# A change to a kernel

A Trainium2 kernel in raw Bass. Each change is traced through the code before it is run; then its result is given, and at the end why.

## The inputs

From the reference program:

~~~python
kernel_name = 'mk_vit_tower_postln_d1_tok_img1024_r4_32d1c8'
~~~

The reference program's inputs, by name, type and shape:

~~~text
x: float32 [16, 3, 96, 96]
L0_tok_ln1_w: float32 [768]
L0_tok_W: float32 [256, 768]
L0_tok_ln2_w: float32 [256]
L0_attn_Wq: float32 [2048, 256]
L0_attn_Wk: float32 [2048, 256]
L0_attn_Wv: float32 [2048, 256]
L0_attn_Wo: float32 [256, 2048]
L0_attn_lambda_q1: float32 [8, 128]
L0_attn_lambda_k1: float32 [8, 128]
L0_attn_lambda_q2: float32 [8, 128]
L0_attn_lambda_k2: float32 [8, 128]
L0_attn_rms_scale: float32 [256]
L0_ffn_Wg: float32 [256, 8]
L0_ffn_W1: float32 [8, 256, 352]
L0_ffn_W2: float32 [8, 256, 352]
L0_ffn_W3: float32 [8, 352, 256]
L0_ffn_Ws1: float32 [256, 704]
L0_ffn_Ws2: float32 [256, 704]
L0_ffn_Ws3: float32 [704, 256]
~~~

## The kernel

This version passes the check below. Parts that the changes do not touch are left out, as marked.

~~~python
from contextlib import ExitStack
import concourse.bass as bass
from concourse import mybir
F32 = mybir.dt.float32
F32R = mybir.dt.float32r
U32 = mybir.dt.uint32
ACT = mybir.ActivationFunctionType
ALU = mybir.AluOpType
AX_X = mybir.AxisListType.X
P = 128
IMAGES = 16
IMG_TOK = 36
TOK = IMAGES * IMG_TOK
TILES = 5
TROWS = [min(P, TOK - P * t) for t in range(TILES)]
D = 256
DC = D // P
PATCH = 768
KC = PATCH // P
HEADS = 8
HALF = TOK // 2
GRP = 2 * IMG_TOK
GRPS = HALF // GRP
UNITS = 2 * HEADS
EXPERTS = 8
SHARED0 = 64
CHUNKS = 28
SHARED_CHUNKS = 6
EPS = 1e-5
# ... lines 30 to 32 left out
def build(nc, x, tokw, consts, pe_tab, g2, wqk, wv, wo, ident_d, masks, wg, s12, s3, w12, w3, out):
    ctx = ExitStack()
    with ctx:
        def sb(name, shape, dt=F32):
            return ctx.enter_context(nc.sbuf_tensor(name, shape, dt))
        def sem(name):
            return ctx.enter_context(nc.semaphore(name))
        region = sb("region", [P, TILES * PATCH])
        xr = region[:, :].rearrange("p (t f) -> p t f", t=TILES)
        xg_raw = region[0:GRP, 0:2 * GRPS * D].rearrange("p (g d) -> p g d", d=D)
# ... lines 43 to 45 left out
        h2T = [split_region[:, i * DC * TOK:(i + 1) * DC * TOK].rearrange("p (k n) -> p k n", k=DC) for i in range(2)]
# ... lines 47 to 51 left out
        tw = sb("tw", [P, KC, D])
        tws = [sb(f"tws{i}", [P, KC, D], F32R) for i in range(2)]
        cst = sb("cst", [P, KC + 2 + 4 * HEADS])
        gam1 = cst[:, 0:KC]
        rms = cst[:, KC:KC + 2]
        lam4 = cst[:, KC + 2:KC + 2 + 4 * HEADS].rearrange("p (i j h) -> p i j h", i=2, j=2)
        ident = sb("ident", [P, P])
        ones = sb("ones", [P, P])
        pet = sb("pet", [P, TILES, D])
        g2b = sb("g2b", [P, D])
        mask_raw = sb("mask_raw", [2, GRP + HALF])
        mask = sb("mask", [2, GRP + HALF], F32R)
        bns = sb("bns", [P, TILES, 2, 6])
        mv = sb("mv", [P, TILES, 2])
        rstd = sb("rstd", [P, TILES])
        mhalf = sb("mhalf", [P, TILES])
        h = sb("h", [P, TILES, D])
        hT = [sb(f"hT{i}", [P, DC, TOK], F32R) for i in range(2)]
        xg = [sb(f"xg{i}", [GRP, 2 * GRPS, D], F32R) for i in range(2)]
        lprod = sb("lprod", [P, 2 * HEADS])
        lexp = sb("lexp", [P, 2 * HEADS])
        nlam = sb("nlam", [P, HEADS])
        qk_raw = sb("qk_raw", [P, 2, 4 * D])
        v_raw = sb("v_raw", [P, 2, 2 * D])
        o_raw = sb("o_raw", [P, 2, 2 * D])
        qks = [sb(f"qks{i}", [P, 2, 4 * D], F32R) for i in range(2)]
# ... lines 78 to 92 left out
        wgr = sb("wgr", [P, DC, EXPERTS])
        wgs = [sb(f"wgs{i}", [P, DC, EXPERTS], F32R) for i in range(2)]
# ... lines 95 to 99 left out
        prb = sb("prb", [P, TILES, 4])
        gate = sb("gate", [P, 2, TILES, EXPERTS])
        gateT = sb("gateT", [EXPERTS, TOK])
# ... lines 103 to 109 left out
        ps = ctx.enter_context(nc.psum_tensor("ps", [P, 8, 512], F32))
        h_dram = nc.dram_tensor("h_scratch", (TOK, D), F32, kind="Internal").ap()
        g_dram = nc.dram_tensor("gate_scratch", (EXPERTS * 11, TOK), F32, kind="Internal").ap()
        ld_const = sem("ld_const")
        ld_mask = sem("ld_mask")
        ld_tw = sem("ld_tw")
        h_stored = sem("h_stored")
        ld_xg = sem("ld_xg")
        g_stored = sem("g_stored")
# ... lines 119 to 125 stand in the diff
        dve_t = sem("dve_t")
        pe_z = sem("pe_z")
        stat2 = sem("stat2")
        h_part = sem("h_part")
        h_ready = sem("h_ready")
        pe_ht = sem("pe_ht")
        act_ht = sem("act_ht")
        dve_ht = sem("dve_ht")
        tw_scaled = sem("tw_scaled")
        tw_hi = sem("tw_hi")
        tw_lo = sem("tw_lo")
        xg_hi = sem("xg_hi")
        xg_lo = sem("xg_lo")
        lam_prod = sem("lam_prod")
        pe_lam = sem("pe_lam")
        lam_exp = sem("lam_exp")
        lam_part = sem("lam_part")
        lam_ready = sem("lam_ready")
        mask_ready = sem("mask_ready")
        wg_split = sem("wg_split")
# ... lines 146 to 173 left out
        hi_qk = sem("hi_qk")
        lo_qk = sem("lo_qk")
        hi_v = sem("hi_v")
        lo_v = sem("lo_v")
# ... lines 178 to 184 stand in the diff
        dve_h2t = sem("dve_h2t")
        pe_route = sem("pe_route")
        dve_small = sem("dve_small")
        act_small = sem("act_small")
        gate_ready = sem("gate_ready")
        pe_gt = sem("pe_gt")
        gt_ready = sem("gt_ready")
# ... lines 192 to 196 left out
        act_sil = sem("act_sil")
        pool_gate = sem("pool_gate")
        dve_h = sem("dve_h")
# ... lines 200 to 205 left out
        stat4 = sem("stat4")
# ... lines 207 to 209 left out
        ld_qk = [sem(f"ld_qk{i}") for i in range(2)]
# ... lines 211 to 216 left out
        def tcols(t):
            return slice(P * t, P * t + TROWS[t])
        def up_rows(c):
            return SHARED0 if c == 0 else P
        @block.sync
        def _(sp):
# ... lines 223 to 230 stand in the diff
            sp.dma_start(pet[:, 0:4, :], pe_tab[0:512, :].rearrange("(t p) d -> p t d", p=P)).then_inc(ld_const, 16)
            sp.dma_start(pet[0:64, 4, :], pe_tab[512:TOK, :]).then_inc(ld_const, 16)
            sp.dma_start(wgr[:], wg).then_inc(ld_const, 16)
            sp.dma_start(mask_raw[:], masks).then_inc(ld_mask, 16)
            sp.dma_start(qk_raw[:, 1, :], wqk[1, :, :]).then_inc(ld_qk[1], 16)
# ... lines 236 to 238 left out
            for t in range(TILES):
                sp.wait_ge(h_ready, t + 1)
# ... lines 241 to 247 left out
            def head_pair(i):
                for r in range(2):
                    hd = 2 + 2 * i + r
                    sp.wait_ge(lo_qk, 2 * i + r + 1)
                    sp.dma_start(qk_raw[:, r, :], wqk[bass.ds(hd, 1), :, :].rearrange("a p n -> p (a n)")).then_inc(ld_qk[r], 16)
                    sp.wait_ge(lo_v, 2 * i + r + 1)
                    sp.dma_start(v_raw[:, r, :], wv[bass.ds(hd, 1), :, :].rearrange("a p n -> p (a n)")).then_inc(ld_v[r], 16)
                    sp.wait_ge(lo_o, 2 * i + r + 1)
                    sp.dma_start(o_raw[:, r, :], wo[bass.ds(hd, 1), :, :].rearrange("a p n -> p (a n)")).then_inc(ld_o[r], 16)
            with sp.Fori(0, HEADS // 2 - 1) as i:
                head_pair(i)
            sp.wait_ge(gt_ready, 1)
            sp.dma_start(g_dram.rearrange("(e k) n -> e k n", k=11),
                         gateT[:, :].unsqueeze(1).broadcast_to([EXPERTS, 11, TOK])).then_inc(g_stored, 16)
            def load_gate(i, r):
                for b in range(4):
                    sp.dma_start(gates[32 * b:32 * b + 32, r, :],
                                 g_dram[bass.ds(4 * i + b, 1), :].broadcast_to([32, TOK])).then_inc(ld_g[r], 16)
            def load_w(c, r):
                sp.wait_ge(lo_12, c - 1)
                sp.dma_start(r12[:, r, :, :, :], w12[bass.ds(c - 1, 1), :, :].rearrange("a p n -> p (a n)")).then_inc(ld_12[r], 16)
                sp.wait_ge(lo_3, c - 1)
                sp.dma_start(r3[:, r, :], w3[bass.ds(c - 1, 1), :, :].rearrange("a p n -> p (a n)")).then_inc(ld_3[r], 16)
            load_w(2, 0)
            sp.wait_ge(g_stored, 16)
            for r in range(4):
                load_gate(r, r)
            load_w(3, 1)
            for c in range(4, 10):
                load_w(c, c % 2)
            def gate_rest(c, r4):
                sp.wait_ge(pool_gate, 2 * (c - 4 - SHARED_CHUNKS) + 2)
                load_gate(c - SHARED_CHUNKS, r4)
                load_w(c, r4 % 2)
# ... lines 282 to 286 left out
            for t in range(TILES):
                sp.wait_ge(y_done, t + 1)
                sp.dma_start(out[P * t:P * t + TROWS[t], :], h[0:TROWS[t], t, :]).then_inc(out_stored, 16)
            sp.wait_ge(out_stored, 16 * TILES)
        def mm3(o, lhs, rhs, first, last):
            nc.tensor.matmul(o, lhs[0], rhs[0], start=first, stop=False)
            nc.tensor.matmul(o, lhs[0], rhs[1], start=False, stop=False)
# ... lines 294 to 300 stand in the diff
                if t >= 2:
                    pe.wait_ge(dve_t, 2 * (t - 1))
                for k in range(KC):
                    l = nc.tensor.transpose(ps[:, 2 * (t % 2) + k // 3, P * (k % 3):P * (k % 3) + n],
                                            xr[0:n, t, P * k:P * k + P], ident[0:n, 0:n])
                    if k % 3 == 2:
                        l.then_inc(pe_t, 1)
            def token_product(t):
# ... lines 309 to 315 stand in the diff
                    l = mm3(ps[0:n, 4 + t % 2, 0:D], [a[:, k, tcols(t)] for a in xT], [a[:, k, :] for a in tws],
                            k == 0, k == KC - 1)
                l.then_inc(pe_z, 1)
            def h_transposes(t):
                n = TROWS[t]
                pe.wait_ge(h_ready, t + 1)
                if t >= 2:
                    pe.wait_ge(dve_ht, t - 1)
# ... lines 324 to 346 stand in the diff
                    else:
# ... lines 348 to 354 left out
            def scores(u, it):
# ... lines 356 to 414 left out
            def output_tiles(hd, it, tiles):
                for t in tiles:
# ... lines 417 to 427 left out
                    for k in range(DC):
# ... lines 429 to 434 stand in the diff
                    project(s + 1, it, 1)
                if 1 <= s <= UNITS:
                    attn_transpose(s, it)
                if s + 1 < UNITS:
# ... lines 439 to 449 left out
                if 1 <= s <= UNITS:
# ... lines 451 to 457 stand in the diff
                    step(4 + r, i)
            for s in range(12, 19):
                step(s)
            pe.wait_ge(dve_f, 5 * HEADS)
            for t in range(TILES):
# ... lines 463 to 466 left out
                for k in range(DC):
# ... lines 468 to 479 stand in the diff
                if v % 2 == 0:
                    pe.wait_ge(lo_12, c + 1 + 2 * it)
                if v >= 2:
                    pe.wait_ge(act_sil, v - 1 + 4 * it)
                for i in range(2):
                    if v >= 2 and i == 1:
                        pe.wait_ge(dve_h, v - 1 + 4 * it)
                    for k in range(DC):
                        l = mm3(ps[0:m, 2 * (v % 2) + i, 0:HALF], [a[:, cs, i, k, 0:m] for a in w12s],
                                [a[:, k, cols] for a in h2T], k == 0, k == DC - 1)
                    l.then_inc(pe_up, 1)
            def down(v, it=0):
                c, cs, m = v // 2, (v // 2) % 2, up_rows(v // 2)
                if v % 2 == 0:
                    pe.wait_ge(lo_3, c + 1 + 2 * it)
                pe.wait_ge(dve_hl, v + 1 + 4 * it)
                for k in range(DC):
                    l = mm3(ps[:, 4 + 2 * (v % 2) + k, 0:HALF], [a[0:m, cs, P * k:P * k + P] for a in w3s],
                            [a[0:m, v % 2, :] for a in hh], c == 0, c == CHUNKS - 1)
# ... lines 499 to 515 stand in the diff
                    down(4 + r, i)
            for v in range(52, 56):
                if v + 2 < 2 * CHUNKS:
                    up(v + 2)
# ... lines 520 to 529 left out
        def _(act):
            def copy(o, i, scale=1.0):
# ... lines 532 to 539 stand in the diff
                    act.wait_ge(pe_t, 2 * t + b + 1)
                    copy(xT[0][:, 3 * b:3 * b + 3, tcols(t)],
                         ps[:, 2 * (t % 2) + b, 0:384].rearrange("p (k n) -> p k n", k=3)[:, :, 0:n]).then_inc(act_t, 1)
            def h_hi(t):
                n = TROWS[t]
# ... lines 545 to 557 stand in the diff
            def step(s, it=0):
                if s + 1 < UNITS:
                    proj_hi(s + 1, it, 0)
                    proj_hi(s + 1, it, 1)
                if 1 <= s <= UNITS:
                    act.wait_ge(pe_pt, s + 4 * it)
                    copy(aT[0][:], ps[0:GRP, 6, 0:HALF]).then_inc(act_pt, 1)
# ... lines 565 to 570 left out
                if 1 <= s <= UNITS:
                    u = s - 1
                    for k in range(DC):
                        act.wait_ge(pe_ax, 2 * u + k + 1 + 8 * it)
                        copy(axT[0][:, k, :], ps[:, k, 0:HALF]).then_inc(act_ax, 1)
                    for e in range(DC):
                        act.wait_ge(pe_o, 2 * u + e + 1 + 8 * it)
                        copy(oT[0][:, (u // 2) % 2, e, HALF * (u % 2):HALF * (u % 2) + HALF], ps[:, 2 + e, 0:HALF],
                             rms[:, e:e + 1]).then_inc(act_hi, 1)
                        if u >= 1 and e == 0:
                            act.wait_ge(pool_sq, u + 4 * it)
# ... lines 582 to 588 stand in the diff
                if s % 2 == 0 and s < UNITS:
# ... lines 590 to 593 left out
                    copy(vs[0][:, hd % 2, :], v_raw[:, hd % 2, :]).then_inc(hi_v, 1)
                    if hd >= 2:
# ... lines 596 to 602 stand in the diff
                    step(4 + r, i)
            for s in range(12, 17):
                step(s)
            for t in range(TILES):
                n = TROWS[t]
# ... lines 608 to 615 stand in the diff
                if v >= 2:
                    act.wait_ge(dve_h, v - 1 + 4 * it)
                nc.scalar.activation(sil[0:m, v % 2, :], ps[0:m, 2 * (v % 2), 0:HALF], ACT.Silu).then_inc(act_sil, 1)
            def hidden_hi(v, it=0):
                m = up_rows(v // 2)
                act.wait_ge(dve_h, v + 1 + 4 * it)
# ... lines 622 to 636 stand in the diff
        @block.vector
        def _(dve):
            V = nc.vector
            V.memset(mhalf[:], -0.5)
            V.memset(ones[:], 1.0)
            V.memset(logit[:], 0.0)
            V.memset(ms[:], 1.0)
# ... lines 644 to 654 stand in the diff
                for b in range(2):
                    l = V.bn_stats(bns[0:n, t, b, :], xr[0:n, t, 384 * b:384 * b + 384])
                l.then_inc(stat1, 1)
                dve.wait_ge(stat1, 2 * t + 1)
# ... lines 659 to 665 stand in the diff
                n = TROWS[t]
                for b in range(2):
                    dve.wait_ge(act_t, 2 * t + b + 1)
                    c = slice(3 * b, 3 * b + 3)
                    V.tensor_tensor(xT[1][:, c, tcols(t)],
                                    ps[:, 2 * (t % 2) + b, 0:384].rearrange("p (k n) -> p k n", k=3)[:, :, 0:n],
                                    xT[0][:, c, tcols(t)].bitcast(F32), ALU.subtract).then_inc(dve_t, 1)
# ... lines 673 to 692 stand in the diff
                V.tensor_tensor(hT[1][:, :, tcols(t)],
                                ps[:, 6 + t % 2, 0:D].rearrange("p (k n) -> p k n", k=DC)[:, :, 0:n],
# ... lines 695 to 729 stand in the diff
                return a[:, :].rearrange("p (j g) -> p j g", j=2)
# ... lines 731 to 734 left out
            def subtract_max(u, it):
# ... lines 736 to 738 left out
                for j in range(2):
# ... lines 740 to 753 stand in the diff
                V.tensor_tensor(qkT[1][:, j, :], ps[:, j, 0:HALF], qkT[0][:, j, :].bitcast(F32),
                                ALU.subtract).then_inc(dve_q, 1)
            def add_tiles(hd, it, tiles):
                for t in tiles:
                    n = TROWS[t]
                    if t == 0:
                        dve.wait_ge(pool_rinv, hd + 1 + 2 * it)
                        if hd >= 1:
                            dve.wait_ge(dve_f, 5 * hd + 10 * it)
                    dve.wait_ge(pe_f, 5 * hd + t + 1 + 10 * it)
                    V.scalar_tensor_tensor(h[0:n, t, :], ps[0:n, (6, 7, 6, 7, 6)[t], 0:D], rinv[0:n, t:t + 1], h[0:n, t, :],
                                           ALU.mult, ALU.add).then_inc(dve_f, 1)
            def step(s, it=0):
# ... lines 767 to 779 left out
                if s % 2 == 1 and s >= 3:
# ... lines 781 to 786 left out
                    V.tensor_scalar(ms[0:64, 4:5], ps[0:64, 7, 4:5], c / D, EPS * c, ALU.mult, ALU.add).then_inc(dve_stat, 1)
                if 1 <= s <= UNITS:
                    for k in range(DC):
# ... lines 790 to 802 stand in the diff
                    for e in range(DC):
                        dve.wait_ge(act_o, 2 * u + e + 1 + 8 * it)
# ... lines 805 to 811 stand in the diff
                    step(4 + r, i)
            def split12_hi(c, it=0):
                m = up_rows(c)
                if c >= 2:
                    dve.wait_ge(pe_up, 4 * (c - 1) + 8 * it)
                dve.wait_ge(ld_12[c % 2], 16 * (c // 2 + 1 + it))
                V.tensor_copy(w12s[0][:, c % 2, :, :, 0:m], r12[:, c % 2, :, :, 0:m]).then_inc(hi_12, 1)
            def split3_hi(c, it=0):
                m = up_rows(c)
                if c >= 2:
                    dve.wait_ge(pe_dn, 2 * (c - 1) + 4 * it)
                dve.wait_ge(ld_3[c % 2], 16 * (c // 2 + 1 + it))
                V.tensor_copy(w3s[0][0:m, c % 2, :], r3[0:m, c % 2, :]).then_inc(hi_3, 1)
# ... lines 825 to 833 left out
            def norm_stats(t, start, done):
                n = TROWS[t]
                V.bn_stats(bns[0:n, t, 0, :], h[0:n, t, :]).then_inc(done, 1)
                dve.wait_ge(done, start + 2 * t + 1)
                V.bn_aggr(mv[0:n, t, :], bns[0:n, t, 0, :]).then_inc(done, 1)
            dve.wait_ge(dve_f, 5 * HEADS)
            for t in range(TILES):
# ... lines 841 to 847 stand in the diff
                n = TROWS[t]
                dve.wait_ge(act_h2t, t + 1)
                V.tensor_tensor(h2T[1][:, :, tcols(t)],
                                ps[:, 4 + t % 2, 0:D].rearrange("p (k n) -> p k n", k=DC)[:, :, 0:n],
                                h2T[0][:, :, tcols(t)].bitcast(F32), ALU.subtract).then_inc(dve_h2t, 1)
            def route():
                dve.wait_ge(pe_route, 1)
                dve.wait_ge(iota_ready, 1)
                V.tensor_copy(logit[:, 0:4, :], ps[:, 6, 0:32].rearrange("p (t e) -> p t e", e=EXPERTS))
                V.tensor_copy(logit[0:64, 4, :], ps[0:64, 6, 32:40]).then_inc(dve_small, 1)
# ... lines 858 to 882 left out
            def hidden(v, it=0):
                m = up_rows(v // 2)
                if v < 2 * SHARED_CHUNKS:
                    dve.wait_ge(act_sil, v + 1 + 4 * it)
                else:
                    dve.wait_ge(pool_gate, v - 2 * SHARED_CHUNKS + 1 + 4 * it)
                dve.wait_ge(pe_up, 2 * v + 2 + 8 * it)
                if v >= 2:
                    dve.wait_ge(act_h, v - 1 + 4 * it)
                    dve.wait_ge(dve_hl, v - 1 + 4 * it)
                V.tensor_tensor(hraw[0:m, v % 2, :], ps[0:m, 2 * (v % 2) + 1, 0:HALF], sil[0:m, v % 2, :],
                                ALU.mult).then_inc(dve_h, 1)
            def hidden_lo(v, it=0):
                m = up_rows(v // 2)
                dve.wait_ge(act_h, v + 1 + 4 * it)
# ... lines 898 to 923 stand in the diff
                V.tensor_copy(yT[:, k, 0:HALF], ps[:, 4 + k, 0:HALF]).then_inc(y_ready, 1)
            for t in range(TILES):
                n = TROWS[t]
                dve.wait_ge(pe_yt, t + 1)
                V.tensor_tensor(h[0:n, t, :], ps[0:n, t % 4, 0:D], h[0:n, t, :], ALU.add).then_inc(y_tok, 1)
                dve.wait_ge(y_tok, t + 1)
# ... lines 930 to 936 stand in the diff
        def _(pool):
            G = nc.gpsimd
# ... lines 939 to 971 stand in the diff
                    pool.wait_ge(hi_qk, hd + 1 + 2 * it)
                    lo(qks[1][:, hd % 2, :], qk_raw[:, hd % 2, :], qks[0][:, hd % 2, :], lo_qk)
                if s % 2 == 1 and 0 <= s - 1 < UNITS:
# ... lines 975 to 1006 left out
            def split12_lo(c, it=0):
                m = up_rows(c)
                pool.wait_ge(hi_12, c + 1 + 2 * it)
                lo(w12s[1][:, c % 2, :, :, 0:m], r12[:, c % 2, :, :, 0:m], w12s[0][:, c % 2, :, :, 0:m], lo_12)
            def split3_lo(c, it=0):
                m = up_rows(c)
                pool.wait_ge(hi_3, c + 1 + 2 * it)
                lo(w3s[1][0:m, c % 2, :], r3[0:m, c % 2, :], w3s[0][0:m, c % 2, :], lo_3)
            step(16)
            step(17)
            split12_lo(0)
# ... lines 1018 to 1024 stand in the diff
                    pool.wait_ge(act_sil, v + 1 + 4 * it)
                    if v % 2 == 0:
                        g = c - SHARED_CHUNKS
                        gate_loads(g, it)
# ... lines 1029 to 1039 stand in the diff
                ffn_step(v)
            def ffn_step8(v, i):
                c = v // 2
                cols = slice(HALF * (v % 2), HALF * (v % 2) + HALF)
                pool.wait_ge(act_sil, v + 1 + 8 * i)
                if v % 2 == 0:
# ... lines 1046 to 1061 stand in the diff
    from concourse.bass_utils import run_bass_kernel_spmd as run
    f = {k: np.asarray(v) for k, v in inputs.items()}
# ... lines 1064 to 1105 left out
~~~

## The check

Each version is built for the chip and then run in the instruction-level simulator with its race detector on. The run must end, and the outputs must be finite and agree with the reference within bounds. A version can fail by a data race, a semaphore race, a deadlock, NaN or inf, wrong values, a read of memory that it has not written, or a refusal by the build. The simulator fills memory that was never written with NaN and refuses most reads of bytes that still belong to an earlier tile.

## Change 1, to the kernel above

~~~diff
--- before.py
+++ after.py
@@ -119,7 +119,12 @@
         out_stored = sem("out_stored")
         mem_ready = sem("mem_ready")
         stat1 = sem("stat1")
-        rstd_ready = sem("rstd_ready")
+        rstd1 = sem("rstd1")
+        rstd2 = sem("rstd2")
+        rstd3 = sem("rstd3")
+        rstd4 = sem("rstd4")
+        ld_ident = sem("ld_ident")
+        eps_added = sem("eps_added")
         xn_ready = sem("xn_ready")
         pe_t = sem("pe_t")
         act_t = sem("act_t")
@@ -178,7 +183,6 @@
         hi_o = sem("hi_o")
         lo_o = sem("lo_o")
         stat3 = sem("stat3")
-        stat3a = sem("stat3a")
         h2_ready = sem("h2_ready")
         pe_h2t = sem("pe_h2t")
         act_h2t = sem("act_h2t")
@@ -223,8 +227,8 @@
             for t in range(TILES):
                 sp.dma_start(xr[0:TROWS[t], t, :], x[P * t:P * t + TROWS[t], :]).then_inc(ld_x[t], 16)
                 if t == 0:
-                    sp.dma_start(ident[:], ident_d).then_inc(ld_const, 16)
-                    sp.dma_start(cst[:], consts).then_inc(ld_const, 16)
+                    sp.dma_start(ident[:], ident_d).then_inc(ld_ident, 16)
+                    sp.dma_start(cst[:], consts).then_inc(ld_tw, 16)
                     sp.dma_start(tw[:], tokw).then_inc(ld_tw, 16)
             sp.dma_start(qk_raw[:, 0, :], wqk[0, :, :]).then_inc(ld_qk[0], 16)
             sp.dma_start(g2b[:], g2.broadcast_to([P, D])).then_inc(ld_const, 16)
@@ -294,7 +298,7 @@
             return nc.tensor.matmul(o, lhs[1], rhs[0], start=False, stop=last)
         @block.tensor
         def _(pe):
-            pe.wait_ge(ld_const, 16 * 6)
+            pe.wait_ge(ld_ident, 16)
             def patch_transposes(t):
                 n = TROWS[t]
                 pe.wait_ge(xn_ready, t + 1)
@@ -309,7 +313,7 @@
                 n = TROWS[t]
                 pe.wait_ge(dve_t, 2 * (t + 1))
                 if t == 0:
-                    pe.wait_ge(tw_lo, 1)
+                    pe.wait_ge(tw_lo, 2)
                 if t >= 2:
                     pe.wait_ge(h_ready, t - 1)
                 for k in range(KC):
@@ -324,23 +328,31 @@
                 for k in range(DC):
                     l = nc.tensor.transpose(ps[:, 6 + t % 2, P * k:P * k + n], h[0:n, t, P * k:P * k + P], ident[0:n, 0:n])
                 l.then_inc(pe_ht, 1)
-            for t in range(TILES + 2):
-                if t < TILES:
-                    patch_transposes(t)
-                if 1 <= t <= TILES:
-                    token_product(t - 1)
-                if t >= 2:
-                    h_transposes(t - 2)
-            pe.wait_ge(lam_prod, 1)
-            pe.wait_ge(mem_ready, 1)
-            nc.tensor.matmul(ps[:, 0, 0:2 * HEADS], ones[:, :], lprod[:, :], start=True, stop=True).then_inc(pe_lam, 1)
+            def lambda_sums():
+                pe.wait_ge(mem_ready, 1)
+                pe.wait_ge(lam_prod, 1)
+                nc.tensor.matmul(ps[:, 7, 0:2 * HEADS], ones[:, :], lprod[:, :], start=True, stop=True).then_inc(pe_lam, 1)
+            patch_transposes(0)
+            lambda_sums()
+            patch_transposes(1)
+            token_product(0)
+            patch_transposes(2)
+            token_product(1)
+            patch_transposes(3)
+            token_product(2)
+            h_transposes(0)
+            patch_transposes(4)
+            token_product(3)
             pe.wait_ge(lam_exp, 1)
+            h_transposes(1)
+            token_product(4)
+            h_transposes(2)
             def project(u, it, j):
                 hd, hs, bank = u // 2, (u // 2) % 2, j
                 if j == 0:
                     pe.wait_ge(lo_qk, hd + 1 + 2 * it)
-                    if u == 0:
-                        pe.wait_ge(dve_ht, TILES)
+                    if u <= 1:
+                        pe.wait_ge(dve_ht, 3 if u == 0 else TILES)
                 if u >= 3:
                     if j < 2:
                         pe.wait_ge(dve_ax, 2 * (u - 3) + j + 1 + 8 * it)
@@ -429,6 +441,11 @@
                         l = mm3(ps[0:n, bank, 0:D], [a[:, hd % 2, k, tcols(t)] for a in oT],
                                 [a[:, hd % 2, k * D:k * D + D] for a in os_], k == 0, k == DC - 1)
                     l.then_inc(pe_f, 1)
+            for j in range(4):
+                project(0, 0, j)
+            h_transposes(3)
+            h_transposes(4)
+            scores(0, 0)
             def step(s, it=0):
                 if s + 1 < UNITS:
                     project(s + 1, it, 0)
@@ -451,7 +468,7 @@
                     values(s - 1, it)
                 if s + 1 < UNITS:
                     scores(s + 1, it)
-            for s in range(-1, 4):
+            for s in range(0, 4):
                 step(s)
             with pe.Fori(0, 2) as i:
                 for r in range(4):
@@ -468,12 +485,6 @@
                     l = nc.tensor.transpose(ps[:, 4 + t % 2, P * k:P * k + n], h[0:n, t, P * k:P * k + P], ident[0:n, 0:n])
                 l.then_inc(pe_h2t, 1)
             pe.wait_ge(dve_h2t, TILES)
-            pe.wait_ge(wg_split, 2)
-            for t in range(TILES):
-                for k in range(DC):
-                    l = mm3(ps[0:TROWS[t], 6, EXPERTS * t:EXPERTS * t + EXPERTS], [a[:, k, tcols(t)] for a in h2T],
-                            [a[:, k, :] for a in wgs], k == 0, k == DC - 1)
-            l.then_inc(pe_route, 1)
             def up(v, it=0):
                 c, cs, m = v // 2, (v // 2) % 2, up_rows(v // 2)
                 cols = slice(HALF * (v % 2), HALF * (v % 2) + HALF)
@@ -499,17 +510,29 @@
                 l.then_inc(pe_dn, 1)
             up(0)
             up(1)
+            pe.wait_ge(wg_split, 2)
+            for t in range(TILES):
+                for k in range(DC):
+                    l = mm3(ps[0:TROWS[t], 6, EXPERTS * t:EXPERTS * t + EXPERTS], [a[:, k, tcols(t)] for a in h2T],
+                            [a[:, k, :] for a in wgs], k == 0, k == DC - 1)
+            l.then_inc(pe_route, 1)
             up(2)
+            down(0)
+            up(3)
+            pe.wait_ge(dve_small, 1)
+            down(1)
+            up(4)
+            down(2)
+            up(5)
+            down(3)
             pe.wait_ge(gate_ready, 1)
-            for t in range(TILES):
-                l = nc.tensor.transpose(ps[0:EXPERTS, 6 + t // 3, P * (t % 3):P * (t % 3) + TROWS[t]],
+            pe.wait_ge(act_sil, 5)
+            pe.wait_ge(dve_h, 5)
+            for t in range(TILES):
+                l = nc.tensor.transpose(ps[0:EXPERTS, t // 3, P * (t % 3):P * (t % 3) + TROWS[t]],
                                         gate[0:TROWS[t], 0, t, :], ident[0:TROWS[t], 0:TROWS[t]])
             l.then_inc(pe_gt, 1)
             pe.wait_ge(gt_ready, 1)
-            down(0)
-            for v in range(1, 4):
-                up(v + 2)
-                down(v)
             with pe.Fori(0, 12) as i:
                 for r in range(4):
                     up(6 + r, i)
@@ -532,8 +555,6 @@
                 return nc.scalar.activation(o, i, ACT.Copy, scale=scale)
             act.wait_ge(tw_scaled, 1)
             copy(tws[0][:], tw[:]).then_inc(tw_hi, 1)
-            act.wait_ge(ld_qk[0], 16)
-            copy(qks[0][:, 0, :], qk_raw[:, 0, :]).then_inc(hi_qk, 1)
             def patches_hi(t):
                 n = TROWS[t]
                 for b in range(2):
@@ -545,13 +566,18 @@
                 act.wait_ge(pe_ht, t + 1)
                 copy(hT[0][:, :, tcols(t)],
                      ps[:, 6 + t % 2, 0:D].rearrange("p (k n) -> p k n", k=DC)[:, :, 0:n]).then_inc(act_ht, 1)
-            for t in range(TILES + 2):
-                if t < TILES:
-                    patches_hi(t)
-                if t >= 2:
-                    h_hi(t - 2)
+            patches_hi(0)
             act.wait_ge(pe_lam, 1)
-            nc.scalar.activation(lexp[:], ps[:, 0, 0:2 * HEADS], ACT.Exp).then_inc(lam_exp, 1)
+            nc.scalar.activation(lexp[:], ps[:, 7, 0:2 * HEADS], ACT.Exp).then_inc(lam_exp, 1)
+            patches_hi(1)
+            act.wait_ge(ld_qk[0], 16)
+            copy(qks[0][:, 0, :], qk_raw[:, 0, :]).then_inc(hi_qk, 1)
+            patches_hi(2)
+            patches_hi(3)
+            h_hi(0)
+            patches_hi(4)
+            h_hi(1)
+            h_hi(2)
             def proj_hi(u, it, j):
                 act.wait_ge(pe_q, 4 * u + j + 1 + 16 * it)
                 copy(qkT[0][:, j, :], ps[:, j, 0:HALF]).then_inc(act_q, 1)
@@ -582,7 +608,7 @@
                         nc.scalar.activation(sq[:, e, :], ps[:, 2 + e, 0:HALF], ACT.Square).then_inc(act_o, 1)
                 if s % 2 == 1 and (s + 3) // 2 < HEADS:
                     hd = (s + 3) // 2
-                    if s >= 1:
+                    if hd >= 2:
                         act.wait_ge(pe_q, 8 * (hd - 1) + 16 * it)
                     act.wait_ge(ld_qk[hd % 2], 16 * (hd // 2 + 1 + it))
                     copy(qks[0][:, hd % 2, :], qk_raw[:, hd % 2, :]).then_inc(hi_qk, 1)
@@ -596,7 +622,15 @@
                         act.wait_ge(pe_f, 5 * (hd - 1) + 10 * it)
                     act.wait_ge(ld_o[hd % 2], 16 * (hd // 2 + 1 + it))
                     copy(os_[0][:, hd % 2, :], o_raw[:, hd % 2, :]).then_inc(hi_o, 1)
-            for s in range(-1, 4):
+            for j in range(4):
+                proj_hi(0, 0, j)
+            h_hi(3)
+            h_hi(4)
+            act.wait_ge(ld_qk[1], 16)
+            copy(qks[0][:, 1, :], qk_raw[:, 1, :]).then_inc(hi_qk, 1)
+            act.wait_ge(ld_xg, 16)
+            copy(xg[0][:], xg_raw).then_inc(xg_hi, 1)
+            for s in range(0, 4):
                 step(s)
             with act.Fori(0, 2) as i:
                 for r in range(4):
@@ -608,8 +642,6 @@
                 act.wait_ge(pe_h2t, t + 1)
                 copy(h2T[0][:, :, tcols(t)],
                      ps[:, 4 + t % 2, 0:D].rearrange("p (k n) -> p k n", k=DC)[:, :, 0:n]).then_inc(act_h2t, 1)
-            act.wait_ge(dve_small, 3)
-            nc.scalar.activation(prb[:, :, 1:2], prb[:, :, 0:1], ACT.Exp).then_inc(act_small, 1)
             def silu(v, it=0):
                 m = up_rows(v // 2)
                 act.wait_ge(pe_up, 2 * v + 1 + 8 * it)
@@ -622,15 +654,16 @@
                 if v >= 2:
                     act.wait_ge(pe_dn, v - 1 + 4 * it)
                 copy(hh[0][0:m, v % 2, :], hraw[0:m, v % 2, :]).then_inc(act_h, 1)
-            silu(0)
-            for v in range(3):
-                silu(v + 1)
+            for v in range(4):
+                silu(v)
                 hidden_hi(v)
+                if v == 1:
+                    act.wait_ge(dve_small, 3)
+                    nc.scalar.activation(prb[:, :, 1:2], prb[:, :, 0:1], ACT.Exp).then_inc(act_small, 1)
             with act.Fori(0, 13) as i:
                 for r in range(4):
                     silu(4 + r, i)
-                    hidden_hi(3 + r, i)
-            hidden_hi(55)
+                    hidden_hi(4 + r, i)
             act.wait_ge(pe_dn, 2 * CHUNKS)
             for k in range(DC):
                 copy(yT[:, k, HALF:TOK], ps[:, 6 + k, 0:HALF]).then_inc(y_ready, 1)
@@ -644,11 +677,16 @@
             V.memset(mv[:], 1.0).then_inc(mem_ready, 1)
             dve.wait_ge(mem_ready, 1)
             def scale_tok_weights():
-                dve.wait_ge(ld_const, 96)
-                dve.wait_ge(ld_tw, 16)
+                dve.wait_ge(ld_tw, 32)
                 for k in range(KC):
                     l = V.tensor_scalar(tw[:, k, :], tw[:, k, :], gam1[:, k:k + 1], None, ALU.mult)
                 l.then_inc(tw_scaled, 1)
+                V.tensor_tensor(lprod[:, :].rearrange("p (i h) -> p i h", i=2), lam4[:, :, 0, :], lam4[:, :, 1, :],
+                                ALU.mult).then_inc(lam_prod, 1)
+            def tok_weights_lo():
+                dve.wait_ge(tw_hi, 1)
+                V.tensor_tensor(tws[1][:, 3:KC, :], tw[:, 3:KC, :], tws[0][:, 3:KC, :].bitcast(F32),
+                                ALU.subtract).then_inc(tw_lo, 1)
             def patch_norm(t):
                 n = TROWS[t]
                 dve.wait_ge(ld_x[t], 16)
@@ -659,7 +697,7 @@
                 V.bn_aggr(mv[0:n, t, :], bns[0:n, t, :, :].rearrange("p b s -> p (b s)")).then_inc(stat1, 1)
             def patch_apply(t):
                 n = TROWS[t]
-                dve.wait_ge(rstd_ready, t + 1)
+                dve.wait_ge(rstd1, t + 1)
                 V.tensor_scalar(xr[0:n, t, :], xr[0:n, t, :], mv[0:n, t, 0:1], rstd[0:n, t:t + 1],
                                 ALU.subtract, ALU.mult).then_inc(xn_ready, 1)
             def patches_lo(t):
@@ -673,20 +711,21 @@
             def token_stats(t):
                 n = TROWS[t]
                 dve.wait_ge(pe_z, t + 1)
-                dve.wait_ge(rstd_ready, t + 1)
                 V.bn_stats(bns[0:n, t, 0, :], ps[0:n, 4 + t % 2, 0:D]).then_inc(stat2, 1)
                 dve.wait_ge(stat2, 2 * t + 1)
                 dve.wait_ge(xn_ready, t + 1)
                 V.bn_aggr(mv[0:n, t, :], bns[0:n, t, 0, :]).then_inc(stat2, 1)
             def token_norm(t):
                 n = TROWS[t]
-                dve.wait_ge(rstd_ready, TILES + t + 1)
-                V.tensor_scalar(h[0:n, t, :], ps[0:n, 4 + t % 2, 0:D], mv[0:n, t, 0:1], rstd[0:n, t:t + 1],
-                                ALU.subtract, ALU.mult).then_inc(h_part, 1)
-                dve.wait_ge(h_part, 2 * t + 1)
-                V.tensor_tensor(h[0:n, t, :], h[0:n, t, :], g2b[0:n, :], ALU.mult).then_inc(h_part, 1)
-                dve.wait_ge(h_part, 2 * t + 2)
-                V.tensor_tensor(h[0:n, t, :], h[0:n, t, :], pet[0:n, t, :], ALU.add).then_inc(h_ready, 1)
+                if t == 0:
+                    dve.wait_ge(ld_const, 16 * 4)
+                dve.wait_ge(stat2, 2 * t + 2)
+                V.scalar_tensor_tensor(h[0:n, t, :], ps[0:n, 4 + t % 2, 0:D], mv[0:n, t, 0:1], g2b[0:n, :],
+                                       ALU.subtract, ALU.mult).then_inc(h_part, 1)
+                dve.wait_ge(h_part, t + 1)
+                dve.wait_ge(rstd2, t + 1)
+                V.scalar_tensor_tensor(h[0:n, t, :], h[0:n, t, :], rstd[0:n, t:t + 1], pet[0:n, t, :],
+                                       ALU.mult, ALU.add).then_inc(h_ready, 1)
             def h_lo(t):
                 n = TROWS[t]
                 dve.wait_ge(act_ht, t + 1)
@@ -695,35 +734,38 @@
                                 hT[0][:, :, tcols(t)].bitcast(F32), ALU.subtract).then_inc(dve_ht, 1)
             patch_norm(0)
             scale_tok_weights()
-            for t in range(1, TILES):
-                patch_norm(t)
-            for t in range(TILES):
-                patch_apply(t)
-                patches_lo(t)
-                if t >= 1:
-                    token_stats(t - 1)
-                if t >= 2:
-                    token_norm(t - 2)
-                if t >= 3:
-                    h_lo(t - 3)
-            V.tensor_tensor(lprod[:, :].rearrange("p (i h) -> p i h", i=2), lam4[:, :, 0, :], lam4[:, :, 1, :],
-                            ALU.mult).then_inc(lam_prod, 1)
-            dve.wait_ge(ld_mask, 16)
-            V.tensor_copy(mask[:], mask_raw[:]).then_inc(mask_ready, 1)
-            token_stats(TILES - 1)
-            token_norm(TILES - 2)
+            patch_apply(0)
+            patch_norm(1)
+            tok_weights_lo()
+            patch_apply(1)
+            patches_lo(0)
+            patch_norm(2)
+            patch_apply(2)
+            patches_lo(1)
+            patch_norm(3)
+            patch_apply(3)
+            token_stats(0)
+            patches_lo(2)
+            patch_norm(4)
+            patch_apply(4)
+            token_norm(0)
+            token_stats(1)
+            patches_lo(3)
+            token_norm(1)
+            h_lo(0)
+            token_stats(2)
+            patches_lo(4)
+            token_norm(2)
+            h_lo(1)
+            token_stats(3)
+            token_norm(3)
             h_lo(2)
-            token_norm(TILES - 1)
-            h_lo(3)
-            h_lo(4)
             dve.wait_ge(lam_exp, 1)
             V.tensor_tensor(nlam[:], lexp[:, HEADS:2 * HEADS], lexp[:, 0:HEADS], ALU.subtract).then_inc(lam_part, 1)
             dve.wait_ge(lam_part, 1)
             V.tensor_scalar(nlam[:], nlam[:], -LAMBDA_INIT, None, ALU.add).then_inc(lam_ready, 1)
-            dve.wait_ge(lam_ready, 1)
-            V.tensor_copy(wgs[0][:], wgr[:]).then_inc(wg_split, 1)
-            dve.wait_ge(wg_split, 1)
-            V.tensor_tensor(wgs[1][:], wgr[:], wgs[0][:].bitcast(F32), ALU.subtract).then_inc(wg_split, 1)
+            dve.wait_ge(ld_mask, 16)
+            V.tensor_copy(mask[:], mask_raw[:]).then_inc(mask_ready, 1)
             s_view = ps[0:GRP, 4:6, 0:HALF].rearrange("p j (g n) -> p j g n", g=GRPS)
             p_view = prob[:, :, :].rearrange("p (j g) n -> p j g n", j=2)
             def stats_view(a):
@@ -740,14 +782,15 @@
                     l = V.tensor_tensor(p_view[:, j, :, :], s_view[:, j, :, :],
                                         stats_view(smax)[:, j, :].unsqueeze(2).broadcast_to([GRP, GRPS, GRP]), ALU.subtract)
                 l.then_inc(dve_sub, 1)
-            def row_scale(u, it):
+            def row_sum(u, it):
                 dve.wait_ge(act_exp, u + 1 + 4 * it)
                 V.tensor_reduce(ssum[:], prob[:], AX_X, ALU.add).then_inc(dve_sum, 1)
+            def row_reciprocal(u, it):
                 dve.wait_ge(dve_sum, u + 1 + 4 * it)
                 V.reciprocal(rsum[:], ssum[:]).then_inc(dve_rec, 1)
+            def lambda_scale(u, it):
                 dve.wait_ge(dve_rec, u + 1 + 4 * it)
-                hcol = u // 2 if isinstance(it, int) else bass.ds(u // 2 + 2 * it, 1)
-                lam = nlam[0:GRP, u // 2:u // 2 + 1] if isinstance(it, int) else nlam[0:GRP, hcol]
+                lam = nlam[0:GRP, u // 2:u // 2 + 1] if isinstance(it, int) else nlam[0:GRP, bass.ds(u // 2 + 2 * it, 1)]
                 V.tensor_scalar(rsum[:, GRPS:2 * GRPS], rsum[:, GRPS:2 * GRPS], lam, None, ALU.mult).then_inc(dve_r, 1)
             def proj_lo(u, it, j):
                 dve.wait_ge(act_q, 4 * u + j + 1 + 16 * it)
@@ -790,13 +833,21 @@
                         dve.wait_ge(act_ax, 2 * (s - 1) + k + 1 + 8 * it)
                         V.tensor_tensor(axT[1][:, k, :], ps[:, k, 0:HALF], axT[0][:, k, :].bitcast(F32),
                                         ALU.subtract).then_inc(dve_ax, 1)
-                if 0 <= s < UNITS:
-                    row_scale(s, it)
-                if s >= 3:
-                    if s % 2 == 1:
-                        add_tiles((s - 3) // 2, it, (0, 1, 2))
-                    else:
-                        add_tiles((s - 4) // 2, it, (3, 4))
+                hd, tiles = ((s - 3) // 2, [0, 1, 2]) if s % 2 == 1 else ((s - 4) // 2, [3, 4])
+                adding = s >= 3
+                scaling = 0 <= s < UNITS
+                if adding:
+                    add_tiles(hd, it, tiles[0:1])
+                if scaling:
+                    row_sum(s, it)
+                if adding:
+                    add_tiles(hd, it, tiles[1:2])
+                if scaling:
+                    row_reciprocal(s, it)
+                if adding:
+                    add_tiles(hd, it, tiles[2:3])
+                if scaling:
+                    lambda_scale(s, it)
                 if 1 <= s <= UNITS:
                     u = s - 1
                     cols = slice(HALF * (u % 2), HALF * (u % 2) + HALF)
@@ -805,7 +856,22 @@
                         V.scalar_tensor_tensor(oT[1][:, (u // 2) % 2, e, cols], ps[:, 2 + e, 0:HALF], rms[:, e:e + 1],
                                                oT[0][:, (u // 2) % 2, e, cols].bitcast(F32),
                                                ALU.mult, ALU.subtract).then_inc(dve_o, 1)
-            for s in range(-1, 4):
+            proj_lo(0, 0, 0)
+            proj_lo(0, 0, 1)
+            token_stats(4)
+            token_norm(4)
+            proj_lo(0, 0, 2)
+            proj_lo(0, 0, 3)
+            h_lo(3)
+            h_lo(4)
+            dve.wait_ge(lam_ready, 1)
+            V.tensor_copy(wgs[0][:], wgr[:]).then_inc(wg_split, 1)
+            dve.wait_ge(wg_split, 1)
+            V.tensor_tensor(wgs[1][:], wgr[:], wgs[0][:].bitcast(F32), ALU.subtract).then_inc(wg_split, 1)
+            step(0)
+            dve.wait_ge(xg_hi, 1)
+            V.tensor_tensor(xg[1][:], xg_raw, xg[0][:].bitcast(F32), ALU.subtract).then_inc(xg_lo, 1)
+            for s in range(1, 4):
                 step(s)
             with dve.Fori(0, 2) as i:
                 for r in range(4):
@@ -841,7 +907,7 @@
                 norm_stats(t, 0, stat3)
             for t in range(TILES):
                 n = TROWS[t]
-                dve.wait_ge(rstd_ready, 2 * TILES + t + 1)
+                dve.wait_ge(rstd3, t + 1)
                 V.tensor_scalar(h[0:n, t, :], h[0:n, t, :], mv[0:n, t, 0:1], rstd[0:n, t:t + 1],
                                 ALU.subtract, ALU.mult).then_inc(h2_ready, 1)
             for t in range(TILES):
@@ -898,26 +964,26 @@
                 V.tensor_tensor(hh[1][0:m, v % 2, :], hraw[0:m, v % 2, :], hh[0][0:m, v % 2, :].bitcast(F32),
                                 ALU.subtract).then_inc(dve_hl, 1)
             def ffn_step(v, it=0):
-                if v < 2 * CHUNKS:
-                    hidden(v, it)
-                if v >= 1:
-                    hidden_lo(v - 1, it)
-                if v % 2 == 1:
-                    if v // 2 + 2 < CHUNKS:
-                        split12_hi(v // 2 + 2, it)
-                    if v // 2 + 1 < CHUNKS:
-                        split3_hi(v // 2 + 1, it)
+                if v % 2 == 0 and v >= 2:
+                    split3_hi(v // 2, it)
+                hidden(v, it)
+                hidden_lo(v, it)
+                if v % 2 == 1 and v // 2 + 2 < CHUNKS:
+                    split12_hi(v // 2 + 2, it)
+            ffn_step(0)
+            ffn_step(1)
             route()
-            ffn_step(0)
+            for v in range(2, 5):
+                ffn_step(v)
             dve.wait_ge(pe_gt, 1)
-            V.tensor_copy(gateT[:, 0:384], ps[0:EXPERTS, 6, 0:384])
-            V.tensor_copy(gateT[:, 384:TOK], ps[0:EXPERTS, 7, 0:192]).then_inc(gt_ready, 1)
-            for v in range(1, 2 * SHARED_CHUNKS):
+            V.tensor_copy(gateT[:, 0:384], ps[0:EXPERTS, 0, 0:384])
+            V.tensor_copy(gateT[:, 384:TOK], ps[0:EXPERTS, 1, 0:192]).then_inc(gt_ready, 1)
+            for v in range(5, 2 * SHARED_CHUNKS):
                 ffn_step(v)
             with dve.Fori(0, 10) as i:
                 for r in range(4):
                     ffn_step(2 * SHARED_CHUNKS + r, i)
-            for v in range(52, 57):
+            for v in range(52, 56):
                 ffn_step(v)
             dve.wait_ge(pe_dn, 2 * CHUNKS)
             for k in range(DC):
@@ -930,7 +996,7 @@
                 norm_stats(t, 0, stat4)
             for t in range(TILES):
                 n = TROWS[t]
-                dve.wait_ge(rstd_ready, 3 * TILES + t + 1)
+                dve.wait_ge(rstd4, t + 1)
                 V.tensor_scalar(h[0:n, t, :], h[0:n, t, :], mv[0:n, t, 0:1], rstd[0:n, t:t + 1],
                                 ALU.subtract, ALU.mult).then_inc(y_done, 1)
         @block.gpsimd
@@ -939,33 +1005,29 @@
             steps = [0]
             def lo(o, i, hi, done):
                 return G.tensor_tensor(o, i, hi.bitcast(F32), ALU.subtract).then_inc(done, 1)
-            def inv_std(t, done, start):
+            def inv_std(t, done, start, ready):
                 pool.wait_ge(done, start + 2 * t + 2)
                 n = TROWS[t]
-                G.tensor_scalar(mv[0:n, t, 1:2], mv[0:n, t, 1:2], EPS, 1.0, ALU.add, ALU.mult).then_inc(stat3a, 1)
+                G.tensor_scalar(mv[0:n, t, 1:2], mv[0:n, t, 1:2], EPS, 1.0, ALU.add, ALU.mult).then_inc(eps_added, 1)
                 steps[0] += 1
-                pool.wait_ge(stat3a, steps[0])
-                G.tensor_tensor(rstd[0:n, t:t + 1], mv[0:n, t, 1:2], mhalf[0:n, 0:1], ALU.pow).then_inc(rstd_ready, 1)
+                pool.wait_ge(eps_added, steps[0])
+                G.tensor_tensor(rstd[0:n, t:t + 1], mv[0:n, t, 1:2], mhalf[0:n, 0:1], ALU.pow).then_inc(ready, 1)
             G.iota(iota[:], pattern=[[1, EXPERTS]], base=0, channel_multiplier=0,
                    allow_small_or_imprecise_dtypes=True).then_inc(iota_ready, 1)
             pool.wait_ge(mem_ready, 1)
-            inv_std(0, stat1, 0)
+            inv_std(0, stat1, 0, rstd1)
+            inv_std(1, stat1, 0, rstd1)
             pool.wait_ge(tw_hi, 1)
-            inv_std(1, stat1, 0)
-            inv_std(2, stat1, 0)
-            inv_std(3, stat1, 0)
-            inv_std(4, stat1, 0)
-            lo(tws[1][:], tw[:], tws[0][:], tw_lo)
-            for t in range(3):
-                inv_std(t, stat2, 0)
+            lo(tws[1][:, 0:3, :], tw[:, 0:3, :], tws[0][:, 0:3, :], tw_lo)
+            inv_std(2, stat1, 0, rstd1)
+            inv_std(3, stat1, 0, rstd1)
+            inv_std(0, stat2, 0, rstd2)
+            inv_std(4, stat1, 0, rstd1)
+            inv_std(1, stat2, 0, rstd2)
             pool.wait_ge(hi_qk, 1)
             lo(qks[1][:, 0, :], qk_raw[:, 0, :], qks[0][:, 0, :], lo_qk)
-            for t in range(3, TILES):
-                inv_std(t, stat2, 0)
-            pool.wait_ge(ld_xg, 16)
-            G.tensor_copy(xg[0][:], xg_raw).then_inc(xg_hi, 1)
-            pool.wait_ge(xg_hi, 1)
-            lo(xg[1][:], xg_raw, xg[0][:], xg_lo)
+            for t in range(2, TILES):
+                inv_std(t, stat2, 0, rstd2)
             def step(s, it=0):
                 if s % 2 == 0 and (s + 2) // 2 < HEADS:
                     hd = (s + 2) // 2
@@ -1018,7 +1080,7 @@
             split12_lo(1)
             split3_lo(0)
             for t in range(TILES):
-                inv_std(t, stat3, 0)
+                inv_std(t, stat3, 0, rstd3)
             def ffn_step(v, it=0):
                 if v >= 2 * SHARED_CHUNKS:
                     c = v // 2
@@ -1029,11 +1091,10 @@
                     cols = slice(HALF * (v % 2), HALF * (v % 2) + HALF)
                     G.tensor_tensor(sil[:, v % 2, :], sil[:, v % 2, :], gates[:, (c - SHARED_CHUNKS) % 4, cols],
                                     ALU.mult).then_inc(pool_gate, 1)
-                if v % 2 == 1:
-                    if v // 2 + 2 < CHUNKS:
-                        split12_lo(v // 2 + 2, it)
-                    if v // 2 + 1 < CHUNKS:
-                        split3_lo(v // 2 + 1, it)
+                if v % 2 == 0 and v >= 2:
+                    split3_lo(v // 2, it)
+                if v % 2 == 1 and v // 2 + 2 < CHUNKS:
+                    split12_lo(v // 2 + 2, it)
             def gate_loads(g, it):
                 pool.wait_ge(ld_g[g % 4], 64 * (g // 4 + 1 + it))
             for v in range(0, 2 * SHARED_CHUNKS):
@@ -1046,16 +1107,17 @@
                     gate_loads(c - SHARED_CHUNKS, i)
                 G.tensor_tensor(sil[:, v % 2, :], sil[:, v % 2, :], gates[:, (c - SHARED_CHUNKS) % 4, cols],
                                 ALU.mult).then_inc(pool_gate, 1)
-                if v % 2 == 1:
+                if v % 2 == 0:
+                    split3_lo(c, 2 * i)
+                else:
                     split12_lo(c + 2, 2 * i)
-                    split3_lo(c + 1, 2 * i)
             with pool.Fori(0, 5) as i:
                 for r in range(8):
                     ffn_step8(2 * SHARED_CHUNKS + r, i)
             for v in range(52, 56):
                 ffn_step(v)
             for t in range(TILES):
-                inv_std(t, stat4, 0)
+                inv_std(t, stat4, 0, rstd4)
 def kernel(**inputs):
     import numpy as np
     import concourse.bacc as bacc
~~~

### Trace

1. The diff, hunk by hunk.
   - Semaphores: `rstd_ready` becomes `rstd1`..`rstd4`; `ld_ident` and `eps_added` are new; `stat3a` goes.
   - SP start: `ident` counts on `ld_ident`, `cst` on `ld_tw`.
   - PE front: the token loop is unrolled, the lambda matmul moves to bank 7, `project(0,..)` and `scores(0,0)` come before `step(0)`, and the `dve_ht` wait is split 3/TILES.
   - PE FFN: the route matmuls follow `up(1)`, downs 0..3 come before the gate transposes, and those move from banks 6,7 to banks 0,1.
   - ACT: the same reordering; it takes the `xg[0]` copy; the gate Exp moves inside the silu loop; `hidden_hi` loses its lag.
   - DVE: half of `tws[1]`, a fused `token_norm`, a split row scale, `xg[1]`, a new `ffn_step`, and `route()` after `ffn_step(1)`.
   - Pool: `inv_std` takes its semaphore, `tws[1]` 0:3 only, split order.

2. Load counts. `ld_const` now gets g2b, two pet pieces and wgr, 64 in all, and `dve.wait_ge(ld_const, 16 * 4)` asks for all four. `ld_tw` gets cst and tw, and `dve.wait_ge(ld_tw, 32)` needs both. The Trainium skill's DMA page warns that partial counts on a shared semaphore tell nothing; these waits take the full total.

3. `tw_lo` has two producers, DVE (chunks 3:6) and Pool (0:3). Can PE pass with one missing? `pe.wait_ge(tw_lo, 2)` needs both.

4. Is there a cycle in the token front?
   - PE: PT0, lambda, PT1, TP0 (dve_t 2, tw_lo 2), PT2, TP1 (dve_t 4), PT3, TP2 (dve_t 6, h_ready 1), HT0, PT4, TP3 (dve_t 8, h_ready 2), HT1, TP4 (dve_t 10, h_ready 3), HT2.
   - DVE: lo1 is followed by stats0 (pe_z 1), which needs only lo0 and tw_lo. lo2 needs PT2; token_norm0 gives h_ready 1; lo3 needs PT3; h_lo0 needs HT0, after TP2 with dve_t 6. lo4 needs PT4, and h_lo2 needs HT2 with h_ready 3 already given.
   - Pool supplies rstd1 1..4, then rstd2 1 after stats0, then rstd1 5 before `patch_apply(4)`.
   No cycle appears.

5. Does `token_stats` lose protection without the `rstd_ready` wait? `patch_apply(t)` on the same queue already waited `rstd1` t+1, and `dve.wait_ge(xn_ready, t + 1)` stands before `bn_aggr`. The new `token_norm` computes (z - mean)*g2, then *rstd + pet, with at most one PSUM input per instruction, and `h_part` now counts once per tile. The arithmetic agrees with the old form.

6. Bank 7: the lambda matmul writes it, ACT reads it, and `h_transposes(1)` rewrites it. `pe.wait_ge(lam_exp, 1)` stands just before. Banks 0..3 for `project(0,..)`: `token_product(4)` waited dve_t 10, so every patch bank has been read. Banks 4,5 for `scores(0,0)`: `h_transposes(4)` waited h_ready 5, after the last read of `token_product(4)`.

7. `xg`: ACT waits `ld_xg` after `h_hi(4)`; h_ready 5 comes from `token_norm(4)`, which needs only proj_lo 0 and 1 ahead of it. DVE makes `xg[1]` after `step(0)`. The printed `values(s - 1, it)` first runs in step 1. The lines that wait `xg_lo` are left out.

8. Row scale interleaved with `add_tiles`: the first add now precedes `row_sum`. Could Pool hold `pool_rinv` behind `dve_r`? Pool lines 975 to 1006 are left out, so this remains open.

9. FFN banks. Route writes bank 6, and `down(1)` into 6,7 waits `dve_small` 1, given after the logit copies. The gate transposes into banks 0,1 follow `act_sil` 5 and `dve_h` 5, the last readers of `up(4)`. The bank reuse is ordered.

10. FFN order on DVE, first trips. The new lines are `ffn_step(0)`, `ffn_step(1)`, `route()`, steps 2..4, then `dve.wait_ge(pe_gt, 1)` and the copies with `.then_inc(gt_ready, 1)`.
   - v=0: hidden(0), hidden_lo(0). No split.
   - v=1: hidden(1), hidden_lo(1), then `if v % 2 == 1 and v // 2 + 2 < CHUNKS: split12_hi(v // 2 + 2, it)`, that is `split12_hi(2)`.
   - `split12_hi(2)` waits pe_up 4 (met by up(0) and up(1)), then `dve.wait_ge(ld_12[c % 2], 16 * (c // 2 + 1 + it))`, that is `ld_12[0]` >= 32.

11. Who brings `ld_12[0]` to 32? Chunk 0 waits for 16 and fills slot 0 once. Chunk 2 is loaded by `load_w(2, 0)`, whose DMA adds the second 16 after `sp.wait_ge(lo_12, c - 1)`. On the SP queue this call stands after `sp.wait_ge(gt_ready, 1)` and the store to `g_dram`. The SP hunks touch only the first loads; between old lines 231 and 293 the line offset stays at 4, so this order is unchanged.

12. Could another load reach 32 sooner? The initial FFN loads are in left-out lines. `split12_hi(4)` would need 48 and `load_w(4, 0)` adds the third 16, so exactly one 16 precedes `load_w(2, 0)`; a second early 16 would contradict the count scheme and overwrite slot 0 ahead of its `lo_12` wait. No earlier source fits.

13. The cycle: DVE in `ffn_step(1)` waits `ld_12[0]` 32; SP's `load_w(2, 0)` waits `gt_ready` 1; `gt_ready` is incremented by the same DVE queue after `ffn_step(4)`. The Trainium skill's PSUM page calls the VectorE queue strict FIFO, so nothing later on it can run. The earlier version ran `route()`, `ffn_step(0)` and the gateT copies before `ffn_step(1)`, so the first split of chunk 2 followed `gt_ready`.

14. What else stalls: `route()` never starts, so `dve_small` stays 0; ACT stops at `act.wait_ge(dve_small, 3)`, PE at `pe.wait_ge(dve_small, 1)` before `down(1)`. Even past this point, `ffn_step(4)` calls `split3_hi(2)`, waiting `ld_3[0]` 32 from the same `load_w(2, 0)`, again before `gt_ready`. Two places close the same loop.

15. Weighing: the front, bank reuse and load counts close. The `pool_rinv` question is open and only possible. The `ld_12[0]`/`gt_ready` loop is met on every schedule, since it rests on program order of two queues. The forecast is a deadlock at the start of the FFN, with the run never reaching the output stores.

Verdict before the run: it deadlocks (chance of passing: 4 in 100).

### Result

The version deadlocked.

~~~text
DeadlockException: Deadlock detected!
simulate(): machine quiescent with 18 timeline(s) still parked — deadlock:
  core 0 I-131: parked on SemWait { wait: SyncWait { sync_type: semaphore, id: 182, ant_name: Some("gt_ready"), wait_mode: sem_ge_imm, wait_value: Some(1), wait_reg: None }, receive_overhead_ns: 0 }
  core 0 I-2314: parked on SemWait { wait: SyncWait { sync_type: semaphore, id: 178, ant_name: Some("dve_small"), wait_mode: sem_ge_imm, wait_value: Some(1), wait_reg: None }, receive_overhead_ns: 12 }
  core 0 I-3031: parked on SemWait { wait: SyncWait { sync_type: semaphore, id: 178, ant_name: Some("dve_small"), wait_mode: sem_ge_imm, wait_value: Some(3), wait_reg: None }, receive_overhead_ns: 8 }
  core 0 I-3879: parked on SemWait { wait: SyncWait { sync_type: semaphore, id: 211, ant_name: Some("ld_12_0"), wait_mode: sem_ge_imm, wait_value: Some(32), wait_reg: None }, receive_overhead_ns: 7 }
  core 0 I-4441: parked on SemWait { wait: SyncWait { sync_type: semaphore, id: 183, ant_name: Some("hi_12"), wait_mode: sem_ge_imm, wait_value: Some(3), wait_reg: None }, receive_overhead_ns: 35 }
[cut]
~~~

## Trying a fix

Step 13 found this: I-3879 is DVE at `ld_12_0` 32, I-131 is SP at `gt_ready` 1. The repair must put `load_w(2, 0)` before SP's wait, and also `load_w(3, 1)`: `ffn_step(3)` calls `split12_hi(3)`, which needs `ld_12[1]` 32 before `gt_ready`. DVE's new order stays.

~~~diff
--- before.py
+++ after.py
@@ -261,7 +261,4 @@
             with sp.Fori(0, HEADS // 2 - 1) as i:
                 head_pair(i)
-            sp.wait_ge(gt_ready, 1)
-            sp.dma_start(g_dram.rearrange("(e k) n -> e k n", k=11),
-                         gateT[:, :].unsqueeze(1).broadcast_to([EXPERTS, 11, TOK])).then_inc(g_stored, 16)
             def load_gate(i, r):
                 for b in range(4):
@@ -274,8 +271,11 @@
                 sp.dma_start(r3[:, r, :], w3[bass.ds(c - 1, 1), :, :].rearrange("a p n -> p (a n)")).then_inc(ld_3[r], 16)
             load_w(2, 0)
+            load_w(3, 1)
+            sp.wait_ge(gt_ready, 1)
+            sp.dma_start(g_dram.rearrange("(e k) n -> e k n", k=11),
+                         gateT[:, :].unsqueeze(1).broadcast_to([EXPERTS, 11, TOK])).then_inc(g_stored, 16)
             sp.wait_ge(g_stored, 16)
             for r in range(4):
                 load_gate(r, r)
-            load_w(3, 1)
             for c in range(4, 10):
                 load_w(c, c % 2)
~~~

`load_w(2, 0)` needs `lo_12` 1 and `lo_3` 1, given before the FFN. `load_w(3, 1)` needs `lo_12` 2, also early, and `lo_3` 2, which `split3_hi(1)` and `split3_lo(1)` in step 2 allow without `gt_ready`. `load_w(4, 0)` is needed only in step 5, after it. Totals per semaphore stay. The remaining risk is a fault later in the FFN that the deadlock hid, or an ordering in left-out lines that rested on `gt_ready`. Chance of passing: 86 in 100.

The patched version passed the check.

The pass confirms that all three splits are fed before `gt_ready` and that no later fault was hidden; the two moved loads were not tested apart, and the patched version was not run on a chip. The patch cures the fault and gives up nothing of the change. The moved loads put no new wait before the store: `gt_ready` follows `up(2)` and `down(2)`, which wait for `lo_12` 2 and `lo_3` 2. `load_w(4, 0)` could stand before the wait too.

## Why change 1 failed

The deciding rule comes from the code's waits and from the strict-FIFO VectorE queue in the Trainium skill's PSUM page: a queue cannot wait for data whose load stands, on another queue, behind a wait for an increment that it gives itself later. Before the change, the vector engine copied `gateT` ahead of `ffn_step(1)`. The skill's hang-debugging page lists unsatisfiable semaphore waits as a cause of hangs, so a chip would hang too (not run).

The trace in hindsight. Steps 10, 11 and 13 decided it. Step 14, "Two places close the same loop": three do. The third is `split12_hi(3)` in `ffn_step(3)`, which the try also mended.

Step 4, "needs only lo0 and tw_lo": PE order also puts `lam_prod` and `xn_ready` 2 before that product. Step 7, "needs only proj_lo 0 and 1": `token_norm(4)` also needs `token_stats(4)` and `rstd2` 5. Neither changes the finding.

Step 12 inferred the first fill from left-out lines; the park at 32 supports it. Steps 7 and 8 left `xg_lo` and `pool_rinv` open; the patched version leaves those lines alone and passes, in the simulator.

To carry over. When work on one in-order queue moves ahead of the increment that another queue waits on, list every wait in the moved work and check that its supplier is not issued behind a wait for that same increment; here each weight split had to be matched with its `load_w` against `gt_ready`.
